# A change to a kernel

A Trainium2 kernel in raw Bass. Each change is traced through the code before it is run; then its result is given, and at the end why.

## The kernel

This version passes the check below. Parts that the changes do not touch are left out, as marked.

~~~python
import math
from contextlib import ExitStack
import concourse.bass as bass
import numpy as np
from concourse import mybir
FP32 = mybir.dt.float32
BF16 = mybir.dt.bfloat16
FP16 = mybir.dt.float16
INT32 = mybir.dt.int32
ALU = mybir.AluOpType
ACT = mybir.ActivationFunctionType
AX = mybir.AxisListType
P = 128
SLOTS = 2
# ... lines 15 to 19 left out
def done(n):
    return n + 1 + HEAD_START
def stored_to(n):
    return 16 * (n + 1)
class Steps:
    def __init__(self, eng, sem):
        self.eng, self.sem, self.base, self.n = eng, sem, 0, 0
# ... lines 27 to 32 left out
def turns(eng, stages, items, unroll=SLOTS):
    most = max(lag for _, lag in stages)
    def turn(k, start):
        for stage, lag in stages:
            if not isinstance(k, int) or 0 <= k - lag < items:
                stage(k - lag, (start - lag) % unroll)
    rounds = (items - most) // unroll
    for k in range(most):
        turn(k, k)
    if rounds > 0:
        with eng.Fori(0, rounds) as i:
            for w in range(unroll):
                turn(i * unroll + most + w, most + w)
    for k in range(most + max(rounds, 0) * unroll, items + most):
        turn(k, k)
class Scope:
# ... lines 49 to 55 left out
    def sb(self, name, shape, dt=FP32):
        return self.ctx.enter_context(self.nc.sbuf_tensor(f"{self.tag}_{name}", shape, dt))
    def ps(self, name, shape, dt=FP32):
        return self.ctx.enter_context(self.nc.psum_tensor(f"{self.tag}_{name}", shape, dt))
    def sem(self, name):
        self.held.append(self.nc.alloc_semaphore(f"{self.tag}_{name}"))
        return self.held[-1]
    def sems(self, name, n=SLOTS):
        return [self.sem(f"{name}{i}") for i in range(n)]
def embed_and_transform(nc, d, dims, modes_sb, afno_sb):
    B, T, D, M = dims["B"], dims["T"], dims["D"], dims["M"]
    TH, H2, F = T // P, D // P, 2 * M
    FLY = 4
    CHUNKS = H2 * (M // MODES_AT_ONCE) // (B // FLY)
    with ExitStack() as ctx:
        s = Scope(nc, ctx, "emb")
        ids = s.sb("ids", [P, B * TH], INT32)
        ident = s.sb("ident", [P, P])
# ... lines 74 to 84 left out
        rows = s.sb("rows", [P, FLY, TH, F])
# ... lines 86 to 92 left out
        loaded = s.sem("loaded")
        ones_set = s.sem("ones_set")
# ... lines 95 to 103 left out
        projected = s.sem("projected")
# ... lines 105 to 110 left out
        with nc.Block() as block:
            @block.sync
            def _(sp):
# ... lines 114 to 127 left out
                def store(b, slot):
                    sp.wait_ge(placed, done(b))
                    sp.dma_start(d["residual"][bass.ds(b, 1)].rearrange("a p c n -> p (a c) n"), x[:, slot])\
                        .then_inc(stored[slot], 16)
# ... lines 132 to 225 left out
            def _(pe):
# ... lines 227 to 239 left out
                def project(b, slot):
                    pe.wait_ge(rows_copied, done(b))
                    pe.wait_ge(products, done(b - 2))
                    for c in range(TH):
                        last = nc.tensor.matmul(p_x[slot % 2][:, c * D:(c + 1) * D], rows_t[:, slot, c * P:(c + 1) * P],
                                                weights[:], start=True, stop=True)
                    last.then_inc(projected, 1)
# ... lines 247 to 256 left out
def mix_modes(nc, dims, modes_sb, afno_sb, mixed_sb):
    B, D, M = dims["B"], dims["D"], dims["M"]
    H2, G = D // P, MODES_AT_ONCE
    NG = M // G
    with ExitStack() as ctx:
# ... lines 262 to 267 left out
        with nc.Block() as block:
            @block.tensor
            def _(pe):
                for h in range(H2):
                    for i in range(NG // SLOTS):
                        for slot in range(SLOTS):
                            n = h * NG + i * SLOTS + slot
                            pe.wait_ge(shrunk, done(n - SLOTS))
                            for g in range(G):
                                out = p_mix[slot][:, g * 2 * B:(g + 1) * 2 * B]
                                for part in range(2):
                                    first = (i * SLOTS + slot) * (G * 3) + g * 3 + 1 - part
                                    parts = modes_sb[:, h, first:first + 2, :].rearrange("p c b -> p (c b)")
# ... lines 281 to 300 left out
def layers(nc, d, dims, mixed_sb):
    B, T, D, M, H = dims["B"], dims["T"], dims["D"], dims["M"], dims["H"]
    NH, TB = dims["NH"], dims["TB"]
    H2, NP, HK = D // P, B // 2, H // P
    NT = 2 * T // P
    W = 2 * T
    KC = dims["KC"]
    NQ = 3 * H2
# ... lines 309 to 313 left out
    with ExitStack() as ctx:
        s = Scope(nc, ctx, "lay")
        ident = s.sb("ident", [P, P])
        ident16 = s.sb("ident16", [P, P], FP16)
        idft = s.sb("idft", [P, T])
        rows = s.sb("rows", [P, 5, D])
# ... lines 320 to 328 left out
        ones = s.sb("ones", [2, P])
# ... lines 330 to 340 left out
        hid = s.sb("hid", [P, HK, W])
# ... lines 342 to 349 left out
        gate = s.sb("gate", [P, H2, W])
        ab = s.sb("ab", [2 * NH, W])
        norms = [{k: s.sb(f"{k}{n}", sh) for k, sh in (("stats", [P, NT, 6]), ("mv", [P, NT, 2]), ("vare", [P, NT]),
                                                      ("nmean", [P, NT]), ("rstd", [P, NT]), ("shift", [P, NT]))}
                 for n in range(3)]
        b_conv = HK + 4 * H2
        b_norm = b_conv + 3 * H2 * KC
        p_t = [s.ps(f"p_t{i}", [P, 2, 512], FP16) for i in range(2)]
# ... lines 358 to 364 left out
        loaded, set_up = s.sem("loaded"), s.sem("set_up")
# ... lines 366 to 372 left out
        stats_done = [s.sem(f"stats_done{n}") for n in range(3)]
        mv_ready = [s.sem(f"mv_ready{n}") for n in range(3)]
        vare_ready = [s.sem(f"vare_ready{n}") for n in range(3)]
        rstd_ready = [s.sem(f"rstd_ready{n}") for n in range(3)]
        shift_ready = [s.sem(f"shift_ready{n}") for n in range(3)]
# ... lines 378 to 389 left out
        n_loads = 10
        with nc.Block() as block:
            @block.sync
            def _(sp):
# ... lines 394 to 418 left out
                def store_qkv(i, slot):
                    for n in range(NQ):
                        kind, hf = n // H2, n % H2
                        sp.wait_ge(silu_done, done(i * NQ + n))
                        for bb in range(2):
                            dst = d["qkv"][kind, :, bass.ds(i * 2 + bb, 1), hf * P:(hf + 1) * P, :]
# ... lines 425 to 434 left out
            def _(pool):
# ... lines 436 to 455 left out
                def row(n):
                    return rows[:, n:n + 1, :].broadcast_to([P, NT, D])
# ... lines 458 to 477 left out
            def _(dve):
# ... lines 479 to 522 left out
                def row(n):
                    return rows[:, n:n + 1, :].broadcast_to([P, NT, D])
# ... lines 525 to 560 left out
                def convolve(i, numbers):
                    for n in numbers:
                        u = i * NQ + n
                        kind, hf = n // H2, n % H2
# ... lines 565 to 567 left out
                        for k in range(KC):
                            tap = KC - 1 - k
                            w = cols[:, b_conv + n * KC + tap:b_conv + n * KC + tap + 1]
                            src = pre[:, n, :, tap:tap + T]
# ... lines 572 to 606 left out
            def _(act):
# ... lines 608 to 640 left out
                def project_rest(i, slot):
# ... lines 642 to 644 left out
                    nc.scalar.activation(ab[:], p_proj[NQ][0:2 * NH, :], ACT.Identity, bias=bab[:],
                                         scale=scale_cols[0:2 * NH, 3, 1:2]).then_inc(ab_ready, 1)
                def take_gates(i, slot):
                    act.wait_ge(gate_stored, stored_to(i))
                    for hf in range(H2):
                        n = NQ + 1 + hf
                        act.wait_ge(proj_done, done(i * USES + n))
                        nc.scalar.activation(gate[:, hf], p_proj[n][:, :], ACT.Silu,
                                             bias=cols[:, HK + NQ + hf:HK + NQ + hf + 1], scale=proj_scale).then_inc(gate_ready, 1)
# ... lines 654 to 675 left out
            def _(pe):
                for sm in (mix_turned, inverted, x2_turned, up_done, down_done, xn_turned, proj_done):
                    pe.sem_inc(sm, HEAD_START)
                pe.wait_ge(loaded, 16 * n_loads)
# ... lines 680 to 686 left out
                nc.tensor.transpose(p_y[0][0:2, 0:P], maxes[:], ident[:]).then_inc(max_turned, 1)
                pe.wait_ge(diag_ready, 1)
                nc.tensor.matmul(p_y[1][:, 0:2], ones[:], diag[:], start=True, stop=True).then_inc(max_spread, 1)
# ... lines 690 to 751 left out
                def project(i, uses):
                    pe.wait_ge(xnt_ready, done(i))
                    for n in uses:
                        if 4 <= n < USES - 1:
                            pe.wait_ge(pre_ready, done(i * NQ + n - 4))
                        elif n == USES - 1:
                            pe.wait_ge(ab_ready, done(i))
                        out = p_proj[n][:, :] if n != NQ else p_proj[n][0:2 * NH, :]
                        for c in range(H2):
                            if n == NQ:
                                at, width = 4 * H2 * D + c * 2 * NH, 2 * NH
                            else:
                                m = n if n < NQ else n - 1
                                at, width = (m // H2 * H2 + c) * D + (m % H2) * P, P
                            for m, (of_w, of_x) in enumerate(HALVES):
                                last = nc.tensor.matmul(out, wp[:, of_w, at:at + width], xnt[:, c, of_x],
                                                        start=(c + m == 0), stop=(c == H2 - 1 and m == 2))
                        last.then_inc(proj_done, 1)
# ... lines 770 to 773 left out
                turns(pe, [(turn_modes, 0), (inverse, 0), (mlp_up, 1), (mlp_down_first, 1), (turn_xn, 2),
                           (mlp_down_rest, 1), (turn_x2, 0), (drained, 0), (project_first, 2), (summed, 1), (project_rest, 2)], NP)
def delta_scan(nc, d, dims):
    B, T, NH, TB, D = dims["B"], dims["T"], dims["NH"], dims["TB"], dims["D"]
    DH = D // NH
    G, NTB = B * NH // P, T // TB
# ... lines 780 to 785 left out
    with ExitStack() as ctx:
        s = Scope(nc, ctx, "scan")
        ident = s.sb("ident", [P, P])
# ... lines 789 to 806 left out
        scales = s.sb("scales", [P, 2, G])
        S = [s.ps(f"S{x}", [P, GC, DH, DH]) for x in range(2)]
        Sk = s.ps("Sk", [P, GC, DH, DH])
        p_o = [s.ps(f"p_o{i}", [P, 512]) for i in range(SLOTS)]
        loaded, cleared = s.sem("loaded"), s.sem("cleared")
        ab_loaded, logits_clipped, ab_opened, ab_mixed, ab_ready = (s.sem("ab_loaded"), s.sem("logits_clipped"), s.sem("ab_opened"),
                                                                s.sem("ab_mixed"), s.sem("ab_ready"))
        first_loaded, group_loaded = s.sems("first_loaded", G), s.sem("group_loaded")
# ... lines 815 to 822 left out
        decayed = [s.sem(f"decayed{x}") for x in range(2)]
        state = [s.sem(f"state{x}") for x in range(2)]
        by_q_ready = [s.sem(f"by_q_ready{x}") for x in range(2)]
        o_summed, o_ready, o_totalled = s.sem("o_summed"), s.sem("o_ready"), s.sem("o_totalled")
# ... lines 827 to 832 stand in the diff
            .rearrange("p (g t) -> p g t", g=G)
        early = Sq[:, 0].rearrange("p e t g d -> p (e t g d)")[:, 0:4 * G * 2 * TB]\
            .rearrange("p (n g k t) -> p n g k t", n=4, g=G, k=2)
        over_alpha = Sq[:, 1].rearrange("p e t g d -> p (e t g d)")[:, 0:G * T].rearrange("p (g t) -> p g t", g=G)
        def groups(x):
            return slice(x * GC, (x + 1) * GC)
        def over_d(kind, slot, gs, t):
            return qk[:, slot, kind, gs, :, bass.ds(t, 1)].broadcast_to([P, gs.stop - gs.start, DH, DH])
        def last_step(tb, sg, st, slot):
            if isinstance(sg, int) and sg * SEG + st == 0:
                return tb * TB - 1, 1 - slot, TB - 1
            return tb * TB + sg * SEG + st - 1, slot, sg * SEG + st - 1
        def tiles(eng, segment):
            def tile(tb, slot, before, after):
                segment(tb, 0, slot, before, after)
# ... lines 848 to 850 left out
            with eng.Fori(0, (NTB - 2) // SLOTS) as k:
                for w in range(SLOTS):
                    tile(k * SLOTS + 1 + w, (1 + w) % SLOTS, True, True)
            tile(NTB - 1, 1, True, False)
        def steady(n):
            return small[:, n]
        with nc.Block() as block:
# ... lines 858 to 864 stand in the diff
                sp.dma_start(ident[:], d["ident"]).then_inc(loaded, 16)
                def load_first(g):
                    for kind in range(3):
                        src = d["qkv"][kind, 0, g * (B // G):(g + 1) * (B // G)].rearrange("b (h e) t -> (b h) (e t)", h=NH)
                        dst = qk[:, 0, kind, g] if kind < 2 else v[:, 0, g]
                        sp.dma_start(dst.rearrange("p e t -> p (e t)"), src).then_inc(first_loaded[g], 16)
                def load_group(tb, g, slot):
                    sp.wait_ge(squared, done(tb * G + g - 1))
                    for kind in range(3):
# ... lines 874 to 906 stand in the diff
                    pool.sem_inc(sm, HEAD_START)
                pool.sem_inc(normed, G)
                pool.sem_inc(factored, G)
                for x in range(2):
# ... lines 911 to 914 left out
                def fold(p, levels):
                    pool.wait_ge(squared, done(p))
                    for level in levels:
                        rows = DH >> (level + 1)
                        to = squares[:, :, 0:rows] if rows > 1 else steady(0).rearrange("p k (a t) -> p k a t", a=1)
# ... lines 920 to 924 left out
                        ins.then_inc(summed if rows == 1 else folded, 1)
                def add_eps(p, root, norm):
                    pool.wait_ge(rooted, done(p))
                    pool.sem_inc(p_gate, 1)
                    nc.gpsimd.tensor_scalar(norm, root, 1e-6, 1.0, ALU.add, ALU.mult).then_inc(normed, 1)
# ... lines 930 to 945 left out
                def difference(x, n, t, slot):
                    pool.wait_ge(red[x], n + 1)
                    nc.gpsimd.tensor_tensor(u[x][:], v[:, slot, groups(x), :, bass.ds(t, 1)].rearrange("p g d a -> p g (d a)"),
                                            r[x][:], ALU.subtract).then_inc(u_ready[x], 1)
# ... lines 950 to 981 left out
                nc.gpsimd.tensor_tensor(scales[:, 0], tot[:, 5], half[:], ALU.pow).then_inc(t_step, 1)
            @block.scalar
            def _(act):
                for sm in (o_totalled, squared, rooted, inv_kept):
                    act.sem_inc(sm, HEAD_START)
# ... lines 987 to 1000 left out
                def keep_inv(p, g, slot, inv):
                    act.wait_ge(inverted, done(p))
                    nc.scalar.activation(inv_q[:, slot, bass.ds(g, 1)].rearrange("p a t -> p (a t)"), inv[:, 0], ACT.Copy).then_inc(inv_kept, 1)
# ... lines 1004 to 1048 left out
                nc.scalar.activation(inv_q[:, 0], early[:, 3, :, 0], ACT.Copy).then_inc(inv_kept, G)
# ... lines 1050 to 1053 left out
            def _(dve):
# ... lines 1055 to 1067 left out
                def reduce(x, n):
                    dve.wait_ge(prod[x], n + 1)
                    nc.vector.tensor_reduce(r[x][:], Sk[:].rearrange("p g e d -> p g d e"), AX.X, ALU.add).then_inc(red[x], 1)
# ... lines 1071 to 1075 left out
                def take_out(pair, t, slot, pair_slot):
                    dve.wait_ge(o_summed, done(pair))
                    dve.sem_inc(v_gate, 1)
                    nc.vector.tensor_tensor(o[:, slot, :, :, bass.ds(t, 2)],
                                            p_o[pair_slot][:, 0:2 * G * DH].rearrange("p (t g d) -> p g d t", t=2, g=G),
                                            inv_q[:, slot, :, bass.ds(t, 2)].rearrange("p g (a t) -> p g a t", a=1)
                                            .broadcast_to([P, G, DH, 2]), ALU.mult).then_inc(o_ready, 1)
                def segment(tb, sg, slot, before, after):
# ... lines 1084 to 1086 left out
                    for st in range(SEG):
                        n, t = tb * TB + sg * SEG + st, sg * SEG + st
                        for x in range(2):
# ... lines 1090 to 1093 left out
                            if before or st > 0:
                                m, m_slot, m_t = last_step(tb, sg, st, slot)
                                if isinstance(tb, int) and tb == 0 and opening and st == 1 and x == 0:
                                    dve.wait_ge(inv_kept, done(G - 1))
                                by_q(x, m, m_t, m_slot, (st - 1) % SEG // 2, (st - 1) % 2, tb * PAIRS + sg * 2 + (st - 1) // 2)
                            if before and x == 0 and st % 2 == 1:
                                if opening:
                                    take_out(pair - 2 + st // 2, TB - 4 + st - 1, 1 - slot, st // 2)
# ... lines 1102 to 1108 stand in the diff
                            if after and st == 2 and x == 1:
                                invert(p, steady(2), steady(3))
                for sm in (summed, inverted, o_ready, k_scaled):
                    dve.sem_inc(sm, HEAD_START)
# ... lines 1113 to 1116 left out
                for g in range(G):
                    if g == G // 2:
                        dve.wait_ge(ab_opened, 3)
                        nc.vector.scalar_tensor_tensor(out=over_alpha, in0=k_scale[:], scalar=1.0, in1=v_scale[:],
                                                       op0=ALU.add, op1=ALU.mult).then_inc(ab_mixed, 1)
# ... lines 1122 to 1125 left out
                    nc.vector.tensor_reduce(early[:, 0, g], o[:, :, g].rearrange("p k e t -> p k t e"), AX.X, ALU.add).then_inc(summed, 1)
                dve.wait_ge(rooted, done(G - 1))
                nc.vector.tensor_scalar(early[:, 2], early[:, 1], 1e-6, None, ALU.add).then_inc(first_step, 1)
# ... lines 1129 to 1132 left out
                nc.vector.tensor_tensor(first_factor, early[:, 3, :, 1], k_scale[:, :, 0:TB], ALU.mult).then_inc(first_step, 1)
# ... lines 1134 to 1144 left out
                dve.wait_ge(o_totalled, done(NTB * G - 1))
# ... lines 1146 to 1149 left out
                nc.vector.tensor_tensor(tot[:, 3], tot[:, 3], tot[:, 4], ALU.subtract).then_inc(var_ready, 1)
                dve.wait_ge(var_ready, 1)
                nc.vector.tensor_scalar(tot[:, 5], tot[:, 3], EPS, None, ALU.add).then_inc(t_step, 1)
# ... lines 1153 to 1155 left out
                nc.vector.tensor_scalar(scales[:, 1], tot[:, 4], -1.0, None, ALU.mult).then_inc(scales_ready, 1)
            @block.tensor
            def _(pe):
# ... lines 1159 to 1167 left out
                def add(x, n):
# ... lines 1169 to 1185 left out
                def two_steps(j, slot, has_last, has_second_last):
# ... lines 1187 to 1195 left out
                    add(1, j * 2 + 1)
# ... lines 1197 to 1200 left out
                with pe.Fori(0, T // 2 // SLOTS - 1) as k:
                    for slot in range(SLOTS):
                        two_steps(k * SLOTS + SLOTS + slot, slot, True, True)
                sum_quarter(T // 2 - 2, 0, 3)
# ... lines 1205 to 1307 stand in the diff
                    steps.at(i * 3)
                    vare, nmean, rstd, rq, shift = (st[k][:, slot] for k in ("vare", "nmean", "rstd", "rq", "shift"))
                    nc.gpsimd.tensor_scalar(vare, st["mv"][:, slot, :, 1], EPS, 1.0, ALU.add, ALU.mult)
                    steps(nc.gpsimd.tensor_scalar(nmean, st["mv"][:, slot, :, 0], -1.0, 0.0, ALU.mult, ALU.add))
# ... lines 1312 to 1363 stand in the diff
                    dve.sem_inc(v_gate, 1)
# ... lines 1365 to 1371 stand in the diff
                    nc.vector.tensor_scalar(rounded[:], xs[:, slot], ROUND, ROUND, ALU.add, ALU.subtract).then_inc(q_step, 1)
                    dve.wait_ge(q_step, i * 2 + 1)
                    nc.vector.tensor_tensor(same[:], rounded[:], rounded[:], ALU.is_equal)
# ... lines 1375 to 1452 stand in the diff
    tok = {k[len("L0_tok_"):]: np.asarray(v) for k, v in inputs.items() if k.startswith("L0_tok_")}
    V, M = tok["freq_real_w"].shape
    D = tok["fte_w"].shape[1]
    NBLK, bs = D // tok["afno_wr"].shape[2], tok["afno_wr"].shape[2]
    H2 = D // P
# ... lines 1458 to 1468 left out
    G = MODES_AT_ONCE
# ... lines 1470 to 1484 left out
    H = tok["mlp_w1"].shape[1]
    NH, KC = attn["Wa"].shape[1], attn["q_conv"].shape[1]
# ... lines 1487 to 1502 left out
    spread = np.zeros((NH, D), np.float32)
    for n in range(NH):
        spread[n, n * (D // NH):(n + 1) * (D // NH)] = 1.0
    out |= {
# ... lines 1507 to 1509 left out
        "rows2": np.broadcast_to(np.stack([attn["bo"], ffn["bias"]]), (P, 2, D)).copy(),
        "ternary": np.ascontiguousarray(ffn["ternary_weight"].T),
        "act_scale": np.broadcast_to(ffn["act_scale"], (P, 1)).copy(),
    }
    return out, dict(B=B, T=T, D=D, M=M, V=V, H=H, NH=NH, KC=KC, TB=32)
def scratch_shapes(dims):
    B, T, D, NH, TB = (dims[k] for k in ("B", "T", "D", "NH", "TB"))
    return {
        "residual": (B, P, T // P, D),
        "hidden": (B // 2, P, 2 * T // P, D),
# ... lines 1520 to 1526 stand in the diff
    B, D, M = dims["B"], dims["D"], dims["M"]
    d = dict(d)
    for name, shape in scratch_shapes(dims).items():
        d[name] = nc.dram_tensor(f"scratch_{name}", shape, FP32).ap()
# ... lines 1531 to 1541 left out
def kernel(**inputs):
    import concourse.bacc as bacc
    from concourse.bass_utils import run_bass_kernel_spmd
    arrays, dims = layout(inputs)
# ... lines 1546 to 1552 left out
~~~

## The check

Each version is built for the chip and then run in the instruction-level simulator with its race detector on. The run must end, and the outputs must be finite and agree with the reference within bounds. A version can fail by a data race, a semaphore race, a deadlock, NaN or inf, wrong values, a read of memory that it has not written, or a refusal by the build. The simulator fills memory that was never written with NaN and refuses most reads of bytes that still belong to an earlier tile.

## Change 1, to the kernel above

~~~diff
--- before.py
+++ after.py
@@ -827,6 +827,7 @@
         o_stored = s.sems("o_stored")
         LOWEST = -60.0
         ALPHA_MIN = 1.0 / (1.0 + math.exp(-LOWEST))
+        s_gate = s.sem("s_gate")
         a_gate, v_gate, e_gate, p_gate = s.sem("a_gate"), s.sem("v_gate"), s.sem("e_gate"), s.sem("p_gate")
         var_ready, t_step, scales_ready, scales_stored = s.sem("var_ready"), s.sem("t_step"), s.sem("scales_ready"), s.sem("scales_stored")
         first_factor = Sq[:, 0].rearrange("p e t g d -> p (e t g d)")[:, 4 * G * 2 * TB:4 * G * 2 * TB + G * TB]\
@@ -858,7 +859,7 @@
             @block.sync
             def _(sp):
                 for slot in range(SLOTS):
-                    sp.sem_inc(o_stored[slot], 16)
+                    sp.sem_inc(o_stored[slot], 16 * G)
                 for kind, to in ((0, alpha), (1, v_scale)):
                     sp.dma_start(to[:], d["ab"][kind].rearrange("(g b) h t -> (b h) g t", g=G)).then_inc(ab_loaded, 16)
                 sp.dma_start(half[:], d["half"][:, 0:G]).then_inc(loaded, 16)
@@ -874,33 +875,37 @@
                         src = d["qkv"][kind, bass.ds(tb, 1), bass.ds(g * (B // G), B // G)].rearrange("a b (h e) t -> (b h) (a e t)", h=NH)
                         dst = qk[:, slot, kind, bass.ds(g, 1)] if kind < 2 else v[:, slot, bass.ds(g, 1)]
                         sp.dma_start(dst.rearrange("p a e t -> p (a e t)"), src).then_inc(group_loaded, 16)
-                def store(tb, slot):
+                def store(tb, g, slot):
                     sp.wait_ge(o_ready, done(tb * PAIRS + PAIRS - 1))
-                    dst = d["o"][bass.ds(tb, 1)].rearrange("a (g b) (h e) t -> (b h) (a g) (e t)", g=G, h=NH)
-                    sp.dma_start(dst, o[:, slot].rearrange("p g e t -> p g (e t)")).then_inc(o_stored[slot], 16)
+                    sp.sem_inc(s_gate, 1)
+                    dst = d["o"][bass.ds(g * (B // G), B // G), :, bass.ds(tb * TB, TB)].rearrange("b (h e) t -> (b h) e t", h=NH)
+                    sp.dma_start(dst, o[:, slot, bass.ds(g, 1)].rearrange("p a e t -> p (a e) t")).then_inc(o_stored[slot], 16)
                 def tile(tb, slot, before):
                     if before:
                         for x in range(2):
                             sp.wait_ge(by_q_ready[x], done(tb * TB - 1))
                     load_group(tb + 1, 0, 1 - slot)
                     if before:
-                        store(tb - 1, 1 - slot)
+                        store(tb - 1, 0, 1 - slot)
                     with sp.Fori(1, G) as g:
                         load_group(tb + 1, g, 1 - slot)
+                        if before:
+                            store(tb - 1, g, 1 - slot)
                 for g in range(G):
                     load_first(g)
                 tile(0, 0, False)
                 with sp.Fori(0, (NTB - 2) // SLOTS) as k:
                     for w in range(SLOTS):
                         tile(k * SLOTS + 1 + w, (1 + w) % SLOTS, True)
-                store(NTB - 2, 0)
-                store(NTB - 1, 1)
+                for tb, slot in ((NTB - 2, 0), (NTB - 1, 1)):
+                    for g in range(G):
+                        store(tb, g, slot)
                 sp.wait_ge(scales_ready, 1)
                 for part in range(2):
                     sp.dma_start(d["scales"][part].rearrange("(g b) h -> (b h) g", g=G), scales[:, part], allow_slow_non_contiguous=True).then_inc(scales_stored, 16)
                 sp.wait_ge(scales_stored, 32)
                 for slot in range(SLOTS):
-                    sp.wait_ge(o_stored[slot], stored_to(NTB // SLOTS))
+                    sp.wait_ge(o_stored[slot], G * stored_to(NTB // SLOTS))
             @block.gpsimd
             def _(pool):
                 for sm in (normed, factored, v_scaled):
@@ -1102,7 +1107,7 @@
                                 else:
                                     if st == 1:
                                         dve.wait_ge(inv_kept, done(tb * G + G - 1))
-                                        dve.wait_ge(o_stored[slot], (tb - slot) * (16 // SLOTS) + 16)
+                                        dve.wait_ge(o_stored[slot], (tb - slot) * (16 * G // SLOTS) + 16 * G)
                                         if not isinstance(tb, int) or tb > 1:
                                             dve.wait_ge(o_totalled, done((tb - 1) * G - 1))
                                     take_out(pair - 2 + st // 2, sg * SEG - 4 + st - 1, slot, st // 2)
@@ -1205,103 +1210,104 @@
                 for quarter in range(QUARTERS):
                     sum_quarter(T // 2 - 1, 1, quarter)
 def finish(nc, d, dims):
-    B, T, NH, TB, D = dims["B"], dims["T"], dims["NH"], dims["TB"], dims["D"]
+    B, T, NH, D = dims["B"], dims["T"], dims["NH"], dims["D"]
     H2, NP, NT, W = D // P, B // 2, 2 * T // P, 2 * T
     QMAX = 127.0
-    FLY = 4
+    FLY, LONG = 4, 16
     with ExitStack() as ctx:
         s = Scope(nc, ctx, "fin")
         ident = s.sb("ident", [P, P])
         identb = s.sb("identb", [P, P], BF16)
+        ones = s.sb("ones", [P, P], BF16)
         spread = s.sb("spread", [NH, H2, P])
         sc = s.sb("sc", [NH, 2, B])
         gn = s.sb("gn", [P, 2, H2])
         gsc = s.sb("gsc", [P, 2, H2, B])
         wo = s.sb("wo", [P, H2, D])
         rows = s.sb("rows", [P, 2, D])
+        row_left = s.sb("row_left", [P, 2, D])
+        row_part = s.sb("row_part", [P, 2, D], BF16)
+        row_parts = s.sb("row_parts", [P, 2, D], BF16)
         tern = s.sb("tern", [P, H2, D], INT32)
         ternf = s.sb("ternf", [P, H2, D])
         rest = s.sb("rest", [P, H2, D])
         parts = s.sb("parts", [P, 3, H2, D], BF16)
         qs = s.sb("qs", [P, 4])
         half = s.sb("half", [P, NT])
-        o = s.sb("o", [P, FLY, H2, 2, T])
+        o = s.sb("o", [P, FLY, H2, W])
         gate = s.sb("gate", [P, FLY, H2, W])
-        hid = s.sb("hid", [P, FLY, NT, D])
-        o_n = s.sb("o_n", [P, FLY, H2, W])
-        y = s.sb("y", [P, FLY, H2, W])
-        h2r = s.sb("h2r", [P, FLY, NT, D])
-        h2 = s.sb("h2", [P, FLY, NT, D])
+        hid = s.sb("hid", [P, LONG, NT, D])
         xs = s.sb("xs", [P, FLY, NT, D])
         rounded = s.sb("rounded", [P, NT, D], BF16)
         clipped = s.sb("clipped", [P, NT, D], BF16)
         same = s.sb("same", [P, NT, D], BF16)
         xq = s.sb("xq", [P, FLY, NT, D], BF16)
         xqt = s.sb("xqt", [P, FLY, H2, W], BF16)
-        outs = s.sb("outs", [P, FLY, NT, D])
         st = {k: s.sb(k, [P, FLY, *sh]) for k, sh in (("stats", [NT, 6]), ("mv", [NT, 2]), ("vare", [NT]), ("nmean", [NT]),
                                                       ("rstd", [NT]), ("rq", [NT]), ("shift", [NT]))}
-        p_g = s.ps("p_g", [P, 512])
         p_o = [s.ps(f"p_o{i}", [P, 512]) for i in range(4)]
         p_f = [s.ps(f"p_f{i}", [P, 512]) for i in range(2)]
         p_t = s.ps("p_t", [P, H2, 512], BF16)
+        p_g = p_f[0]
         loaded, v_step, parts_ready, gsc_ready, spread_done = (s.sem("loaded"), s.sem("v_step"), s.sem("parts_ready"),
                                                                s.sem("gsc_ready"), s.sem("spread_done"))
-        in_loaded = s.sems("in_loaded", FLY)
-        hid_biased, h2_biased = s.sem("hid_biased"), s.sem("h2_biased")
+        ones_set, sc_loaded = s.sem("ones_set"), s.sem("sc_loaded")
+        in_loaded, hid_loaded = s.sems("in_loaded", FLY), s.sems("hid_loaded", FLY)
         o_normed, gated, projected, h2_ready = s.sem("o_normed"), s.sem("gated"), s.sem("projected"), s.sem("h2_ready")
         stats_done, mv_ready, p_step, shift_ready = s.sem("stats_done"), s.sem("mv_ready"), s.sem("p_step"), s.sem("shift_ready")
         xs_ready, q_step, xq_ready = s.sem("xs_ready"), s.sem("q_step"), s.sem("xq_ready")
         turned, xqt_ready, multiplied, out_ready = s.sem("turned"), s.sem("xqt_ready"), s.sem("multiplied"), s.sem("out_ready")
         out_stored = s.sems("out_stored", FLY)
         v_gate, p_gate, a_gate, t_gate = s.sem("v_gate"), s.sem("p_gate"), s.sem("a_gate"), s.sem("t_gate")
-        n_loads = 9
+        n_loads = 8
         with nc.Block() as block:
             @block.sync
             def _(sp):
-                for slot in range(FLY):
-                    sp.sem_inc(out_stored[slot], 16)
-                sp.dma_start(ident[:], d["ident"]).then_inc(loaded, 16)
-                sp.dma_start(spread[:], d["spread"]).then_inc(loaded, 16)
-                sp.dma_start(sc[:], d["scales"].rearrange("k b h -> h k b"), allow_slow_non_contiguous=True).then_inc(loaded, 16)
-                sp.dma_start(gn[:], d["gn"]).then_inc(loaded, 16)
-                sp.dma_start(wo[:], d["wo"].rearrange("(c p) n -> p c n", p=P)).then_inc(loaded, 16)
-                sp.dma_start(rows[:], d["rows2"]).then_inc(loaded, 16)
                 sp.dma_start(tern[:], d["ternary"].rearrange("(c p) n -> p c n", p=P)).then_inc(loaded, 16)
                 sp.dma_start(qs[:, 0:1], d["act_scale"]).then_inc(loaded, 16)
+                sp.dma_start(ident[:], d["ident"]).then_inc(loaded, 16)
+                sp.dma_start(rows[:], d["rows2"]).then_inc(loaded, 16)
+                sp.dma_start(spread[:], d["spread"]).then_inc(loaded, 16)
+                sp.dma_start(gn[:], d["gn"]).then_inc(loaded, 16)
                 sp.dma_start(half[:], d["half"][:, 0:NT]).then_inc(loaded, 16)
-                def load(i, slot):
-                    sp.wait_ge(gated, done(i - FLY))
-                    sp.wait_ge(h2_ready, done(i - FLY))
+                sp.dma_start(wo[:], d["wo"].rearrange("(c p) n -> p c n", p=P)).then_inc(loaded, 16)
+                sp.dma_start(sc[:], d["scales"].rearrange("k b h -> h k b"), allow_slow_non_contiguous=True).then_inc(sc_loaded, 16)
+                def load(i, long):
+                    slot = long % FLY
+                    sp.wait_ge(projected, done(i - FLY))
+                    sp.sem_inc(t_gate, 1)
                     for hf in range(H2):
-                        for bb in range(2):
-                            src = d["o"][:, bass.ds(i * 2 + bb, 1), hf * P:(hf + 1) * P, :].rearrange("k a p t -> p (k a) t")
-                            sp.dma_start(o[:, slot, hf, bb].rearrange("p (k t) -> p k t", t=TB), src).then_inc(in_loaded[slot], 16)
+                        src = d["o"][bass.ds(i * 2, 2), hf * P:(hf + 1) * P, :].rearrange("b p t -> p b t")
+                        sp.dma_start(o[:, slot, hf].rearrange("p (b t) -> p b t", t=T), src).then_inc(in_loaded[slot], 16)
                     sp.dma_start(gate[:, slot], d["gate"][bass.ds(i, 1)].rearrange("a p c t -> p (a c) t")).then_inc(in_loaded[slot], 16)
-                    sp.dma_start(hid[:, slot], d["hidden"][bass.ds(i, 1)].rearrange("a p c n -> p (a c) n")).then_inc(in_loaded[slot], 16)
-                def store(i, slot):
+                    if not isinstance(i, int) or i >= LONG:
+                        sp.wait_ge(out_stored[slot], (i - slot) * (16 // FLY) - 16 * (LONG // FLY - 1))
+                    sp.dma_start(hid[:, long], d["hidden"][bass.ds(i, 1)].rearrange("a p c n -> p (a c) n")).then_inc(hid_loaded[slot], 16)
+                def store(i, long):
                     sp.wait_ge(out_ready, done(i))
-                    sp.dma_start(d["out"][bass.ds(i * 2, 2)].rearrange("b (c p) n -> p (b c) n", p=P), outs[:, slot])\
-                        .then_inc(out_stored[slot], 16)
-                turns(sp, [(load, 0), (store, 7)], NP, FLY)
+                    sp.dma_start(d["out"][bass.ds(i * 2, 2)].rearrange("b (c p) n -> p (b c) n", p=P), hid[:, long])\
+                        .then_inc(out_stored[long % FLY], 16)
+                turns(sp, [(load, 0), (store, 10)], NP, LONG)
                 for slot in range(FLY):
-                    sp.wait_ge(out_stored[slot], stored_to(NP // FLY))
-            IN = 16 * (2 * H2 + 2)
+                    sp.wait_ge(out_stored[slot], 16 * (NP // FLY))
+            IN = 16 * (H2 + 1)
             def inputs(eng, i, slot):
                 eng.wait_ge(in_loaded[slot], (i - slot) * (IN // FLY) + IN)
-            def row(n):
-                return rows[:, n:n + 1, :].broadcast_to([P, NT, D])
             @block.gpsimd
             def _(pool):
-                for sm in (hid_biased, h2_biased, shift_ready):
+                for sm in (gated, shift_ready):
                     pool.sem_inc(sm, HEAD_START)
+                nc.gpsimd.memset(ones[:], 1.0).then_inc(ones_set, 1)
                 pool.wait_ge(loaded, 16 * n_loads)
                 pool.wait_ge(parts_ready, 1)
                 steps = Steps(pool, p_step)
-                def bias_hidden(i, slot):
+                def gate_outputs(i, long):
+                    slot = long % FLY
                     inputs(pool, i, slot)
-                    nc.gpsimd.tensor_tensor(hid[:, slot], hid[:, slot], row(0), ALU.add).then_inc(hid_biased, 1)
-                def scales(i, slot):
+                    pool.wait_ge(o_normed, done(i))
+                    nc.gpsimd.tensor_tensor(o[:, slot], o[:, slot], gate[:, slot], ALU.mult).then_inc(gated, 1)
+                def scales(i, long):
+                    slot = long % FLY
                     pool.wait_ge(mv_ready, done(i))
                     pool.wait_ge(xs_ready, done(i - FLY))
                     pool.sem_inc(p_gate, 1)
@@ -1312,52 +1318,55 @@
                     steps(nc.gpsimd.tensor_tensor(rstd, vare, half[:], ALU.pow))
                     steps(nc.gpsimd.tensor_tensor(rq, rstd, qs[:, 2:3].broadcast_to([P, NT]), ALU.mult))
                     nc.gpsimd.tensor_tensor(shift, nmean, rq, ALU.mult).then_inc(shift_ready, 1)
-                def bias_h2(i, slot):
-                    pool.wait_ge(h2_ready, done(i))
-                    pool.wait_ge(out_ready, done(i - FLY))
-                    nc.gpsimd.tensor_tensor(h2[:, slot], h2r[:, slot], row(1), ALU.add).then_inc(h2_biased, 1)
-                turns(pool, [(scales, 2), (bias_h2, 2), (bias_hidden, 0)], NP, FLY)
+                turns(pool, [(gate_outputs, 1), (scales, 4)], NP, LONG)
             @block.vector
             def _(dve):
-                for sm in (gated, h2_ready, stats_done, mv_ready, xq_ready, out_ready):
+                for sm in (h2_ready, stats_done, mv_ready, xq_ready, out_ready):
                     dve.sem_inc(sm, HEAD_START)
                 step = Steps(dve, v_step)
                 dve.wait_ge(loaded, 16 * n_loads)
                 step(nc.vector.tensor_scalar(qs[:, 1:2], qs[:, 0:1], 1e-5, None, ALU.max))
                 step(nc.vector.reciprocal(qs[:, 2:3], qs[:, 1:2]))
                 step(nc.vector.tensor_copy(identb[:], ident[:]))
-                step(nc.vector.tensor_copy(ternf[:], tern[:]))
-                step(nc.vector.tensor_scalar(ternf[:], ternf[:], -1.0, None, ALU.add))
-                for k in range(3):
-                    step(nc.vector.tensor_copy(parts[:, k], ternf[:]))
-                    step(nc.vector.tensor_copy(rest[:], parts[:, k]))
-                    step(nc.vector.tensor_tensor(ternf[:], ternf[:], rest[:], ALU.subtract))
+                dve.wait_ge(sc_loaded, 16)
                 dve.wait_ge(spread_done, 1)
                 for hf in range(H2):
                     v = p_g[:, hf * 2 * B:(hf + 1) * 2 * B].rearrange("p (k b) -> p k b", k=2)
                     step(nc.vector.tensor_scalar(gsc[:, 0, hf], v[:, 0], gn[:, 0, hf:hf + 1], None, ALU.mult))
                     step(nc.vector.tensor_scalar(gsc[:, 1, hf], v[:, 1], gn[:, 0, hf:hf + 1], gn[:, 1, hf:hf + 1], ALU.mult, ALU.add))
+                dve.sem_inc(gsc_ready, 1)
+                step(nc.vector.tensor_scalar(rows[:, 1], rows[:, 1], qs[:, 2:3], None, ALU.mult))
+                for k in range(3):
+                    step(nc.vector.tensor_copy(row_part[:], rows[:]))
+                    if k < 2:
+                        step(nc.vector.tensor_copy(row_left[:], row_part[:]))
+                        step(nc.vector.tensor_tensor(rows[:], rows[:], row_left[:], ALU.subtract))
+                    if k == 0:
+                        step(nc.vector.tensor_scalar(row_parts[:], row_part[:], ident[:, 0:1], None, ALU.mult))
+                    else:
+                        step(nc.vector.scalar_tensor_tensor(out=row_parts[:], in0=row_part[:], scalar=ident[:, k:k + 1],
+                                                            in1=row_parts[:], op0=ALU.mult, op1=ALU.add))
+                step(nc.vector.tensor_copy(ternf[:], tern[:]))
+                step(nc.vector.tensor_scalar(ternf[:], ternf[:], -1.0, None, ALU.add))
+                for k in range(3):
+                    step(nc.vector.tensor_copy(parts[:, k], ternf[:]))
+                    if k < 2:
+                        step(nc.vector.tensor_copy(rest[:], parts[:, k]))
+                        step(nc.vector.tensor_tensor(ternf[:], ternf[:], rest[:], ALU.subtract))
                 dve.sem_inc(parts_ready, 1)
-                def gate_outputs(i, slot):
-                    inputs(dve, i, slot)
-                    dve.wait_ge(o_normed, done(i))
-                    dve.wait_ge(projected, done(i - FLY))
-                    nc.vector.tensor_tensor(y[:, slot], o_n[:, slot], gate[:, slot], ALU.mult).then_inc(gated, 1)
-                def residual(i, slot):
+                def residual(i, long):
+                    slot = long % FLY
                     dve.wait_ge(projected, done(i))
-                    dve.wait_ge(hid_biased, done(i))
-                    dve.wait_ge(h2_biased, done(i - FLY))
-                    dve.wait_ge(xs_ready, done(i - FLY))
+                    dve.wait_ge(hid_loaded[slot], (i - slot) * (16 // FLY) + 16)
                     for bb in range(2):
                         js = slice(bb * NT // 2, (bb + 1) * NT // 2)
-                        last = nc.vector.tensor_tensor(h2r[:, slot, js],
-                                                       p_o[slot % 2 * 2 + bb][:, :].rearrange("p (c n) -> p c n", n=D),
-                                                       hid[:, slot, js], ALU.add)
+                        last = nc.vector.tensor_tensor(hid[:, long, js], p_o[slot % 2 * 2 + bb][:, :].rearrange("p (c n) -> p c n", n=D),
+                                                       hid[:, long, js], ALU.add)
                     last.then_inc(h2_ready, 1)
                     dve.wait_ge(h2_ready, done(i))
                     dve.wait_ge(mv_ready, done(i - FLY))
                     for j in range(NT):
-                        last = nc.vector.bn_stats(st["stats"][:, slot, j], h2r[:, slot, j])
+                        last = nc.vector.bn_stats(st["stats"][:, slot, j], hid[:, long, j])
                     last.then_inc(stats_done, 1)
                     dve.wait_ge(stats_done, done(i))
                     dve.wait_ge(shift_ready, done(i - FLY))
@@ -1365,7 +1374,8 @@
                     for j in range(NT):
                         last = nc.vector.bn_aggr(st["mv"][:, slot, j], st["stats"][:, slot, j])
                     last.then_inc(mv_ready, 1)
-                def quantise(i, slot):
+                def quantise(i, long):
+                    slot = long % FLY
                     dve.wait_ge(xs_ready, done(i))
                     dve.wait_ge(turned, done(i - FLY))
                     dve.wait_ge(xq_ready, done(i - 1))
@@ -1375,78 +1385,92 @@
                     nc.vector.tensor_scalar(clipped[:], rounded[:], -QMAX, QMAX, ALU.max, ALU.min).then_inc(q_step, 1)
                     dve.wait_ge(q_step, i * 2 + 2)
                     nc.vector.tensor_tensor(xq[:, slot], clipped[:], same[:], ALU.mult).then_inc(xq_ready, 1)
-                def output(i, slot):
+                def output(i, long):
                     dve.wait_ge(multiplied, done(i))
-                    dve.wait_ge(h2_biased, done(i))
-                    dve.wait_ge(out_stored[slot], (i - slot) * (16 // FLY) + 16)
                     for bb in range(2):
                         js = slice(bb * NT // 2, (bb + 1) * NT // 2)
-                        last = nc.vector.scalar_tensor_tensor(out=outs[:, slot, js], in0=p_f[bb][:, :].rearrange("p (c n) -> p c n", n=D),
-                                                              scalar=qs[:, 1:2], in1=h2[:, slot, js], op0=ALU.mult, op1=ALU.add)
+                        last = nc.vector.scalar_tensor_tensor(out=hid[:, long, js], in0=p_f[bb][:, :].rearrange("p (c n) -> p c n", n=D),
+                                                              scalar=qs[:, 1:2], in1=hid[:, long, js], op0=ALU.mult, op1=ALU.add)
                     last.then_inc(out_ready, 1)
-                turns(dve, [(gate_outputs, 1), (residual, 2), (quantise, 3), (output, 6)], NP, FLY)
+                turns(dve, [(output, 9), (residual, 3), (quantise, 6)], NP, LONG)
             @block.scalar
             def _(act):
                 for sm in (o_normed, xs_ready, xqt_ready):
                     act.sem_inc(sm, HEAD_START)
-                act.wait_ge(parts_ready, 1)
-                def norm_outputs(i, slot):
+                act.wait_ge(gsc_ready, 1)
+                def norm_outputs(i, long):
+                    slot = long % FLY
                     inputs(act, i, slot)
-                    act.wait_ge(gated, done(i - FLY))
                     act.sem_inc(a_gate, 1)
                     for hf in range(H2):
                         for bb in range(2):
-                            last = nc.scalar.activation(o_n[:, slot, hf, bb * T:(bb + 1) * T], o[:, slot, hf, bb], ACT.Identity,
+                            ts = slice(bb * T, (bb + 1) * T)
+                            last = nc.scalar.activation(o[:, slot, hf, ts], o[:, slot, hf, ts], ACT.Identity,
                                                         bias=gsc[:, 1, hf, bass.ds(i * 2 + bb, 1)],
                                                         scale=gsc[:, 0, hf, bass.ds(i * 2 + bb, 1)])
                     last.then_inc(o_normed, 1)
-                def scale_x(i, slot):
+                def scale_x(i, long):
+                    slot = long % FLY
                     act.wait_ge(shift_ready, done(i))
                     act.wait_ge(xq_ready, done(i - FLY))
                     for j in range(NT):
-                        last = nc.scalar.activation(xs[:, slot, j], h2r[:, slot, j], ACT.Identity,
+                        last = nc.scalar.activation(xs[:, slot, j], hid[:, long, j], ACT.Identity,
                                                     bias=st["shift"][:, slot, j:j + 1], scale=st["rq"][:, slot, j:j + 1])
                     last.then_inc(xs_ready, 1)
-                def copy_turned(i, slot):
+                def copy_turned(i, long):
                     act.wait_ge(turned, done(i))
                     act.wait_ge(multiplied, done(i - FLY))
-                    nc.scalar.activation(xqt[:, slot], p_t[:, :, :], ACT.Copy).then_inc(xqt_ready, 1)
-                turns(act, [(scale_x, 3), (norm_outputs, 0), (copy_turned, 4)], NP, FLY)
+                    nc.scalar.activation(xqt[:, long % FLY], p_t[:, :, :], ACT.Copy).then_inc(xqt_ready, 1)
+                turns(act, [(norm_outputs, 0), (scale_x, 5), (copy_turned, 7)], NP, LONG)
             @block.tensor
             def _(pe):
                 for sm in (projected, turned, multiplied):
                     pe.sem_inc(sm, HEAD_START)
                 pe.wait_ge(loaded, 16 * n_loads)
+                pe.wait_ge(sc_loaded, 16)
                 for hf in range(H2):
                     last = nc.tensor.matmul(p_g[:, hf * 2 * B:(hf + 1) * 2 * B], spread[:, hf],
                                             sc[:].rearrange("h k b -> h (k b)"), start=True, stop=True)
                 last.then_inc(spread_done, 1)
+                pe.wait_ge(ones_set, 1)
                 pe.wait_ge(parts_ready, 1)
-                def project(i, slot):
+                def bias(to, n):
+                    nc.tensor.matmul(to[:, :], ones[:], row_parts[:, n:n + 1].broadcast_to([P, 2, D]), start=True, stop=False,
+                                     skip_group_check=True)
+                def project(i, long):
+                    slot = long % FLY
                     pe.wait_ge(gated, done(i))
                     pe.wait_ge(h2_ready, done(i - 2))
-                    for j in range(NT):
-                        for hf in range(H2):
-                            last = nc.tensor.matmul(p_o[slot % 2 * 2 + j // 2][:, (j % 2) * D:(j % 2 + 1) * D],
-                                                    y[:, slot, hf, j * P:(j + 1) * P], wo[:, hf], start=(hf == 0), stop=(hf == H2 - 1))
+                    for bb in range(2):
+                        to = p_o[slot % 2 * 2 + bb]
+                        bias(to, 0)
+                        for j in (bb * 2, bb * 2 + 1):
+                            for hf in range(H2):
+                                last = nc.tensor.matmul(to[:, (j % 2) * D:(j % 2 + 1) * D], o[:, slot, hf, j * P:(j + 1) * P], wo[:, hf],
+                                                        start=False, stop=(hf == H2 - 1), skip_group_check=True)
                     last.then_inc(projected, 1)
-                def turn_integers(i, slot):
+                def turn_integers(i, long):
+                    slot = long % FLY
                     pe.wait_ge(xq_ready, done(i))
                     pe.wait_ge(xqt_ready, done(i - 1))
                     for hf in range(H2):
                         for j in range(NT):
                             last = nc.tensor.transpose(p_t[:, hf, j * P:(j + 1) * P], xq[:, slot, j, hf * P:(hf + 1) * P], identb[:])
                     last.then_inc(turned, 1)
-                def multiply(i, slot):
+                def multiply(i, long):
+                    slot = long % FLY
                     pe.wait_ge(xqt_ready, done(i))
                     pe.wait_ge(out_ready, done(i - 1))
-                    for j in range(NT):
-                        for k in range(3):
-                            for hf in range(H2):
-                                last = nc.tensor.matmul(p_f[j // 2][:, (j % 2) * D:(j % 2 + 1) * D], xqt[:, slot, hf, j * P:(j + 1) * P],
-                                                        parts[:, k, hf], start=(k + hf == 0), stop=(k == 2 and hf == H2 - 1))
+                    for bb in range(2):
+                        bias(p_f[bb], 1)
+                        for j in (bb * 2, bb * 2 + 1):
+                            for k in range(3):
+                                for hf in range(H2):
+                                    last = nc.tensor.matmul(p_f[bb][:, (j % 2) * D:(j % 2 + 1) * D], xqt[:, slot, hf, j * P:(j + 1) * P],
+                                                            parts[:, k, hf], start=False, stop=(k == 2 and hf == H2 - 1),
+                                                            skip_group_check=True)
                     last.then_inc(multiplied, 1)
-                turns(pe, [(project, 1), (turn_integers, 4), (multiply, 5)], NP, FLY)
+                turns(pe, [(project, 2), (turn_integers, 7), (multiply, 8)], NP, LONG)
 def layout(inputs):
     x = np.asarray(inputs["x"])
     B, T = x.shape
@@ -1520,7 +1544,7 @@
         "qkv": (3, T // TB, B, D, TB),
         "gate": (B // 2, P, D // P, 2 * T),
         "ab": (2, B, NH, T),
-        "o": (T // TB, B, D, TB),
+        "o": (B, D, T),
         "scales": (2, B, NH),
     }
 def program(nc, d, dims):
~~~

### Trace

1. Hunks in order.
   - `delta_scan`: new `s_gate`; `o_stored` head becomes `16 * G`; `store` goes per group into `d["o"]`, now `(B, D, T)`. The DVE wait on `o_stored` and the end wait scale by G.
   - `finish` allocations: `o_n`, `y`, `h2r`, `h2`, `outs` go. `hid` grows to 16 places. `ones`, `row_left`, `row_part`, `row_parts` come. `p_g` becomes `p_f[0]`.
   - `finish` sync: `n_loads = 8`, with `sc_loaded`, `hid_loaded[4]` and no head on `out_stored`; `turns` runs with unroll 16.
   - `finish` pool: `gate_outputs` in place on `o`; both bias adds go.
   - `finish` vector: bias split into three bf16 parts; residual and output work in place on `hid`.
   - `finish` scalar and tensor: norm in place on `o`; a `bias` matmul opens each bank.
   - `scratch_shapes`: `o`.

2. Scan stores. For tb=2, slot 0 the wait is 2·(16G/2)+16G = 32G: head 16G plus the G stores of tile 0. For tb=1, slot 1 it is 16G, the head. The end wait `G * stored_to(NTB // SLOTS)` is 16G(NTB/2+1), which is the head plus NTB/2 tiles. The G stores of one tile share a semaphore, but the wait asks for all of them, and the next tile of that slot cannot produce `o_ready` before it passes. These counts are exact.

3. Can the interleaved stores deadlock? `store(tb - 1, 0, ...)` already stood between load 0 and load 1 and waits for the same `o_ready` value. The later stores wait for that same value, so they add no new dependency. The destination `(b h) e t` merges because b's stride D·T is NH·DH·T; the source `p (a e) t` has the same sizes. Runs of TB=32 floats are contiguous. `d["o"]` is read in `finish` as `b p t`, which agrees with the new shape.

4. Space. `(j % 2) * D` inside 512 columns, together with the H2 and NT views, fits D=256, T=256, NT=4, W=512. Five 16 KiB buffers go, `hid` gains 48 KiB, and the small rows add about 4 KiB, so SBUF falls. PSUM falls from 8 banks to 7. `p_g` aliases `p_f[0]`: DVE reads it before `sem_inc(parts_ready)`, and PE writes `p_f` only after `pe.wait_ge(parts_ready, 1)`. Closed.

5. Setup loads: tern, qs, ident, rows, spread, gn, half and wo make eight, matching `n_loads = 8`; `sc` has its own semaphore, on which PE and DVE both wait. `ones` is written by GpSimd, and PE waits on `ones_set`.

6. Bias arithmetic. Partition k of `row_parts` carries part k, because `ident[:, k:k + 1]` is 1 only there; an all-ones stationary sums the three parts on every row. `rows[:, 1]` is first multiplied by `qs[:, 2:3]`, the reciprocal, and `output` multiplies by `qs[:, 1:2]`, giving the bias back. Three bf16 parts suffice for fp32. `start=True` covers the whole 512-column bank, so every later `start=False` matmul adds: the Trainium skill's PSUM page says a set bit accumulates and a `first_mm` write sets the bits it writes. The moving operand `[P, 2, D]` has the 512 columns of `to[:, :]`; whether the builder wants equal ranks is not shown.

7. PSUM and `o` reuse. `project(i)` waits `h2_ready` of i-2, so `p_o` pairs alternate safely; `multiply` waits `out_ready` of i-1. `load(i)` waits `projected` of i-4, which follows `gated` and `o_normed`, so in-place `o` and `gate` are free. `in_loaded[slot]` takes three DMAs, 48 per item, and the wait is 48·(i-slot)/4+48. Item i+4 loads only after `projected(i)`, which depends on `in_loaded` of i. This semaphore has one item in flight.

8. `hid` data path. `output(i)` writes `hid[:, long]` after `multiplied(i)`, which follows the chain `xs_ready`, `xq_ready`, `turned`, `xqt_ready`, so the ScalarE read is over. The residual writes before `bn_stats` behind `h2_ready`. Closed by those waits.

9. Does `hid_loaded[slot]` also have one item in flight? Item 0 increments `hid_loaded[0]` by 16 and item 4 does too. `load(4)` waits `projected` of item 0; `project(0)` waits `gated(0)` and `h2_ready` of -2. `gated(0)` needs only `in_loaded` (o and gate) and `o_normed`. Nothing in that chain waits for the `hid` DMA of item 0. Only `residual(0)` waits for it, with `hid_loaded[0] >= 16`, and `load(4)` does not wait for `residual(0)`. Both DMAs may therefore be in flight, and partial increments of each can make 16.

10. `out_stored[slot]`, same question. `load(16)` waits for 16·4-48 = 16 on `out_stored[0]`, meant as the store of item 0. With lag 10, `store(0)` is issued in turn 10 and `store(4)` in turn 14, both before turn 16. `store(4)` waits only on `out_ready`, and `output` lost its wait on `out_stored`. So 16 can be made of some engines' increments from store 0 and some from store 4. The old `output` waited on `out_stored`, which kept one store per slot in flight.

11. Does issue on one queue cure this? The Trainium skill's DMA page says completion is not FIFO per issuing engine, and that two DMAs in flight sharing one semaphore can satisfy a wait before the earlier one has landed; it asks for one semaphore per in-flight slot. There are sixteen `hid` places and four semaphores. The suspicion stands for both.

12. Deadlock over lags: `load(k)` needs `projected` of k-4, issued in PE turn k-2. Before that stands `multiply(k-11)`, needing `out_ready` of k-12 from DVE turn k-3, all older work. `load(16)` needs a store issued six turns earlier. No cycle.

13. Weighing: counts, values, space and bank reuse hold. The fault is that `hid_loaded` and `out_stored` each admit two unordered DMAs per semaphore while a wait asks for the first alone. The `hid_loaded` wait is met first, at item 0 against item 4. The forecast is a semaphore race; what leaves room for a pass is a detector that takes DMAs of one queue as finishing in order.

Verdict before the run: it fails with a semaphore race (chance of passing: 36 in 100).

### Result

The version failed with a semaphore race.

~~~text
SemaphoreRace: SP (I-9671) increments semaphore 111:fin_hid_loaded0 from 16 to 32 and is not ordered after DVE (I-10455)'s wait for it >= 16, which can be met by SP (I-9647) (incremented it to 16) and also by this update: on hardware the wait may pass after either.
~~~

## Trying a fix

Step 9 found it: I-9647 and I-9671 are the hid loads of items 0 and 4, I-10455 is the DVE wait in residual(0). One semaphore per hid place supplies the missing order without delaying loads. Step 10's out_stored slip is mended likewise, counts included.

~~~diff
--- before.py
+++ after.py
@@ -1253,10 +1253,10 @@
                                                                s.sem("gsc_ready"), s.sem("spread_done"))
         ones_set, sc_loaded = s.sem("ones_set"), s.sem("sc_loaded")
-        in_loaded, hid_loaded = s.sems("in_loaded", FLY), s.sems("hid_loaded", FLY)
+        in_loaded, hid_loaded = s.sems("in_loaded", FLY), s.sems("hid_loaded", LONG)
         o_normed, gated, projected, h2_ready = s.sem("o_normed"), s.sem("gated"), s.sem("projected"), s.sem("h2_ready")
         stats_done, mv_ready, p_step, shift_ready = s.sem("stats_done"), s.sem("mv_ready"), s.sem("p_step"), s.sem("shift_ready")
         xs_ready, q_step, xq_ready = s.sem("xs_ready"), s.sem("q_step"), s.sem("xq_ready")
         turned, xqt_ready, multiplied, out_ready = s.sem("turned"), s.sem("xqt_ready"), s.sem("multiplied"), s.sem("out_ready")
-        out_stored = s.sems("out_stored", FLY)
+        out_stored = s.sems("out_stored", LONG)
         v_gate, p_gate, a_gate, t_gate = s.sem("v_gate"), s.sem("p_gate"), s.sem("a_gate"), s.sem("t_gate")
         n_loads = 8
@@ -1282,13 +1282,13 @@
                     sp.dma_start(gate[:, slot], d["gate"][bass.ds(i, 1)].rearrange("a p c t -> p (a c) t")).then_inc(in_loaded[slot], 16)
                     if not isinstance(i, int) or i >= LONG:
-                        sp.wait_ge(out_stored[slot], (i - slot) * (16 // FLY) - 16 * (LONG // FLY - 1))
-                    sp.dma_start(hid[:, long], d["hidden"][bass.ds(i, 1)].rearrange("a p c n -> p (a c) n")).then_inc(hid_loaded[slot], 16)
+                        sp.wait_ge(out_stored[long], (i - long) * (16 // LONG))
+                    sp.dma_start(hid[:, long], d["hidden"][bass.ds(i, 1)].rearrange("a p c n -> p (a c) n")).then_inc(hid_loaded[long], 16)
                 def store(i, long):
                     sp.wait_ge(out_ready, done(i))
                     sp.dma_start(d["out"][bass.ds(i * 2, 2)].rearrange("b (c p) n -> p (b c) n", p=P), hid[:, long])\
-                        .then_inc(out_stored[long % FLY], 16)
+                        .then_inc(out_stored[long], 16)
                 turns(sp, [(load, 0), (store, 10)], NP, LONG)
-                for slot in range(FLY):
-                    sp.wait_ge(out_stored[slot], 16 * (NP // FLY))
+                for place in range(LONG):
+                    sp.wait_ge(out_stored[place], 16 * len(range(place, NP, LONG)))
             IN = 16 * (H2 + 1)
             def inputs(eng, i, slot):
@@ -1358,5 +1358,5 @@
                     slot = long % FLY
                     dve.wait_ge(projected, done(i))
-                    dve.wait_ge(hid_loaded[slot], (i - slot) * (16 // FLY) + 16)
+                    dve.wait_ge(hid_loaded[long], (i - long) * (16 // LONG) + 16)
                     for bb in range(2):
                         js = slice(bb * NT // 2, (bb + 1) * NT // 2)
~~~

Item i+16 reloads a place only after the store of item i, which follows that item's residual wait, so each semaphore has one DMA in flight. The load waits for i - long, which is 16 for item 16. The patch adds 24 semaphores; starting from number 111 the total likely stays below 256. What remains is a second fault later in finish, such as wrong values in the bias matmuls. Chance of passing: 85 in 100.

The patched version passed the check.

The pass confirms that with sixteen semaphores each the `hid_loaded` and `out_stored` waits raise no race, and that the counts and the bias matmuls hold in the simulator; the patched version was not run on a chip. The patch cures the fault, though not by ordering item 4's load after the wait, as the words "supplies the missing order" suggest: the loads of items 0 and 4 may still be in flight together, but they now count on different semaphores. It gives up no part of the change and costs 24 semaphores. The `out_stored` hunks were not run without the `hid_loaded` ones, so their need rests on the code. No other printed place needs the same mend.

## Why change 1 failed

The rule is the Trainium skill's, on its DMA page: one semaphore per in-flight slot, because two DMAs in flight on one semaphore can fill a count between them. Before the change `sp.wait_ge(h2_ready, done(i - FLY))` put each load after the earlier item's residual, and so after `bias_hidden`'s wait on `in_loaded`. A chip may be harmed too: some engines' increments from item 4 can complete the 16 while part of item 0's `hid` is still stale (not run).

The trace in hindsight. The forecast was right, by the cause reported. Step 9 decided it, with step 11 supplying the DMA rule. The result settles the doubt in step 13 about a detector that takes one queue's DMAs as finishing in order: it does not. Step 10's second fault is not named by the message, and no run tested it alone; the patched version does not have it, since `out_stored` also gets `LONG` semaphores and waits on `out_stored[long]`. Step 4's sizes rest on D=256 and T=256, which are not printed as such, and step 6 left the builder's view of operand ranks open; the patched version keeps those matmuls and buffers and passes.

To carry over. When a change deepens a DMA buffer ring or drops a wait from its loader, check that the increments of each semaphore's next DMA are ordered after the consumer's wait for the previous one, or after the increments which that wait counts; here the patched version grew the semaphore count from four to sixteen with the buffer.
